# A change to a kernel

A Trainium2 kernel in raw Bass. Each change is traced through the code before it is run; then its result is given, and at the end why.

## The inputs

From the reference program:

~~~python
kernel_name = 'mk_seq_postln_d1_jaxref_r8_2de4f1'
_drawn_inputs = setup_inputs
def setup_inputs(seed: int=0):
    np.random.seed(seed)
    _w = jnp.asarray
    def _L0_attn_setup():
        import jax, jax.numpy as jnp
        import numpy as np
        B, S, D = (8, 512, 128)
        H, DK, DV, L = (8, 64, 64, 32)
        key = jax.random.key(seed)
        ks = jax.random.split(key, 6)
        x = jax.random.normal(ks[0], (B, S, D), dtype=jnp.float32)
        sd = 1.0 / np.sqrt(D)
        Wq = jax.random.normal(ks[1], (D, H * DK), dtype=jnp.float32) * sd
        Wk = jax.random.normal(ks[2], (D, H * DK), dtype=jnp.float32) * sd
        Wv = jax.random.normal(ks[3], (D, H * DV), dtype=jnp.float32) * sd
        betas = jax.random.normal(ks[4], (1, H, 1, DV), dtype=jnp.float32)
        Wo = jax.random.normal(ks[5], (H * DV, D), dtype=jnp.float32) * (1.0 / np.sqrt(H * DV))
        return {'x': x, 'Wq': Wq, 'Wk': Wk, 'Wv': Wv, 'betas': betas, 'Wo': Wo}
    _L0_attn_in = _L0_attn_setup()
    def _L0_ffn_setup():
        import jax, jax.numpy as jnp
        import numpy as np
        B, S, H, F, E = (4, 256, 128, 512, 8)
        key = jax.random.key(seed)
        ks = jax.random.split(key, 8)
        s = 1.0 / np.sqrt(H)
        sf = 1.0 / np.sqrt(F)
        return {'x': jax.random.normal(ks[0], (B, S, H), jnp.float32), 'wr': jax.random.uniform(ks[1], (H, E), jnp.float32, -s, s), 'br': jax.random.uniform(ks[2], (E,), jnp.float32, -s, s), 'w1': jax.random.uniform(ks[3], (E, H, F), jnp.float32, -s, s), 'b1': jax.random.uniform(ks[4], (E, F), jnp.float32, -s, s), 'w2': jax.random.uniform(ks[5], (E, F, H), jnp.float32, -sf, sf), 'b2': jax.random.uniform(ks[6], (E, H), jnp.float32, -sf, sf)}
    _L0_ffn_in = _L0_ffn_setup()
    _d = {'L0_attn_x': _L0_attn_in['x'], 'L0_attn_Wq': _L0_attn_in['Wq'], 'L0_attn_Wk': _L0_attn_in['Wk'], 'L0_attn_Wv': _L0_attn_in['Wv'], 'L0_attn_betas': _L0_attn_in['betas'], 'L0_attn_Wo': _L0_attn_in['Wo'], 'L0_ffn_wr': _L0_ffn_in['wr'], 'L0_ffn_br': _L0_ffn_in['br'], 'L0_ffn_w1': _L0_ffn_in['w1'], 'L0_ffn_b1': _L0_ffn_in['b1'], 'L0_ffn_w2': _L0_ffn_in['w2'], 'L0_ffn_b2': _L0_ffn_in['b2']}
    _x0 = _d['L0_attn_x']
    _d['L0_attn_x'] = jax.random.normal(jax.random.fold_in(jax.random.key(seed), 1), (1, 2048, 128), dtype=_x0.dtype)
    del _x0
    return _d
def setup_inputs(seed=0):
    import zlib
    import numpy as np
    out = dict(_drawn_inputs(seed))
    spreads = {}
    factors = {'L0_ffn_b1': 3.144}
    for name, (base, spread) in spreads.items():
        noise = np.random.default_rng([zlib.crc32(name.encode()), seed]).standard_normal(out[name].shape)
        drawn = base * np.exp(spread * noise) if base else spread * noise
        out[name] = jnp.asarray(drawn.astype(out[name].dtype))
    for name, factor in factors.items():
        out[name] = (out[name] * factor).astype(out[name].dtype)
    return out
~~~

## The kernel

This version passes the check below. Parts that the changes do not touch are left out, as marked.

~~~python
from contextlib import ExitStack
import concourse.bass as bass
from concourse import mybir
ALU = mybir.AluOpType
ACT = mybir.ActivationFunctionType
AX_X = mybir.AxisListType.X
F32 = mybir.dt.float32
I32 = mybir.dt.int32
U32 = mybir.dt.uint32
P = 128
EPS = 1e-5
def build_program(nc, x, wq, wk, wv, betas, wo, wr, br, w1, b1, w2, b2, out):
    _, S, D = x.shape
    H, DV = betas.shape[1], betas.shape[3]
    DK = wq.shape[1] // H
    L = 32
    E, _, F = w1.shape
    NT = S // P
    NP = H // 2
    HD = H * DV
    FC = F // P
    PL = P - L
    V1 = DV + 1
    NS = (S + E * (P - 1)) // P
    ROW = D + 1
    REGION = S
    DUMMY = E * REGION
    SCALE = 1.0 / float(DK) ** 0.5
    W1P = F + FC
    W2P = FC * D
    assert D == P and 2 * DK == P and DK == DV and P == 4 * L and HD == 512 and F == 512 and NT % 2 == 0
    assert S < 4096 and NS % 2 == 1
    routed = nc.dram_tensor("routed_rows", [DUMMY + P, ROW], F32).ap()
    with ExitStack() as ctx:
        def sb(name, shape, dt=F32):
            return ctx.enter_context(nc.sbuf_tensor(name, shape, dt))
        def sem(name):
            return ctx.enter_context(nc.semaphore(name))
        x_sb = sb("x_sb", [P, NT * D])
        wq_sb, wk_sb, wv_sb = sb("wq_sb", [P, 512]), sb("wk_sb", [P, 512]), sb("wv_sb", [P, 512])
        wo_sb = sb("wo_sb", [P, NP, D])
        wr_sb = sb("wr_sb", [P, E])
        w1_sb = sb("w1_sb", [P, E * W1P])
        w2_sb = sb("w2_sb", [P, E * W2P])
        b2_sb = sb("b2_sb", [P, E * D])
        w1_v = w1_sb[:, :].rearrange("p (e n) -> p e n", e=E)
        w2_v = w2_sb[:, :].rearrange("p (e n) -> p e n", e=E)
        b1_rows = sb("b1_rows", [E * FC, P])
        gate, ungate = sb("gate", [P, HD]), sb("ungate", [P, HD])
        br_bc = sb("br_bc", [P, E])
        ident = sb("ident", [P, P])
        ones = sb("ones", [P, P])
        before = sb("before", [P, P])
        mask = sb("mask", [PL, PL])
        ids_i = sb("ids_i", [P, NT], I32)
        e_i = sb("e_i", [P, E], I32)
        e_f = sb("e_f", [P, E])
        base_f = sb("base_f", [P, E])
        fill = sb("fill", [P, NT, ROW], I32)
        xin = sb("xin", [P, 2, D])
        xT = sb("xT", [P, 2, L + P])
        qT, kT = sb("qT", [P, 2, NP, P]), sb("kT", [P, 2, NP, P])
        sqT, skT = sb("sqT", [P, 2, NP, P]), sb("skT", [P, 2, NP, P])
        q_exp, q_relu = sb("q_exp", [P, HD]), sb("q_relu", [P, HD])
# ... lines 65 to 80 left out
        mv = sb("mv", [P, 2, 2])
        var = sb("var", [P, 2, 1])
        rstd = sb("rstd", [P, 2, 1])
        mhalf, eps = sb("mhalf", [P, 1]), sb("eps", [P, 1])
        x1 = sb("x1", [P, 2, ROW])
        x1T = sb("x1T", [P, 2, P])
        score, cand = sb("score", [P, E]), sb("cand", [P, E])
        top, first = sb("top", [P, 1]), sb("first", [P, 1])
        oh = sb("oh", [P, 2, E])
        cum = sb("cum", [P, E])
        place, place_oh, place_f = sb("place", [P, E]), sb("place_oh", [P, E]), sb("place_f", [P, 1])
        place_i = sb("place_i", [P, 2], I32)
        counts = sb("counts", [1, E])
# ... lines 94 to 107 left out
        xb, yr = sb("xb", [P, 2, D]), sb("yr", [P, 2, D])
        ob = sb("ob", [P, 4, D])
        bank = [ctx.enter_context(nc.psum_tensor(f"bank{i}", [P, 512], F32)) for i in range(8)]
        QB, KB, XB, AB, OB, TB = bank[0], bank[1], bank[2], bank[3:5], bank[5:7], bank[7]
        l_x0, l_x = sem("l_x0"), sem("l_x")
        l_wv, l_wqk, l_beta, l_late = sem("l_wv"), sem("l_wqk"), sem("l_beta"), sem("l_late")
        l_moe = sem("l_moe")
        filler, filled = sem("filler"), sem("filled")
        c_pool, c_id = sem("c_pool"), sem("c_id")
        c_dve, c_dve1 = sem("c_dve"), sem("c_dve1")
        g_exp, g_dve = sem("g_exp"), sem("g_dve")
# ... lines 119 to 127 left out
        n_done, sched = sem("n_done"), sem("sched")
# ... lines 129 to 132 left out
        sent = [sem(f"sent{i}") for i in range(4)]
        def counted(eng, t, lo, hi):
            if isinstance(t, int):
                return lambda d: t + d + 1
            held = {d: eng.snap(t + (d + 1)) for d in range(lo, hi + 1)}
            return lambda d: held[d]
        def wait(eng, semaphore, value):
            if isinstance(value, int) and value <= 0:
                return
            eng.wait_ge(semaphore, value)
        def token_slots(eng, slot):
            for t in range(-1, 4):
                slot(t, t % 2, None)
            with eng.Fori(2, (NT - 2) // 2) as i:
                for u in range(2):
                    slot(eng.snap(i * 2 + u), u, i)
            for t in range(NT - 2, NT + 2):
                slot(t, t % 2, None)
        def tile_in(t, d):
            return not isinstance(t, int) or 0 <= t + d < NT
        def stored_value(t, u, i):
            if i is None:
                return 16 * ((t - 3) // 2 + 1)
            return i * 16 + (16 * u - 16)
        def in_moe(k):
            return 0 <= k < NS
        def turns(k):
            return 16 * (k // 4 + 1)
        def set_block(copy, b, u):
            q = (b + 3) % 4 * L
            return copy(pT[L * b:L * b + L, u, :, q:q + L], pblk[q:q + L, u, :, :])
        block = ctx.enter_context(nc.Block())
        @block.sync
        def _(sp):
            xv = x.rearrange("a (t p) d -> p (a t) d", p=P)
            xd = x_sb[:, :].rearrange("p (t d) -> p t d", d=D)
            def load_x(lo, hi, semaphore):
                sp.dma_start(xd[0:PL, lo:hi], xv[L:P, lo:hi]).then_inc(semaphore, 16)
                sp.dma_start(xd[PL:P, lo:hi], xv[0:L, lo:hi]).then_inc(semaphore, 16)
            load_x(0, 2, l_x0)
            sp.dma_start(wq_sb[:, :], wq).then_inc(l_wqk, 16)
            sp.dma_start(wk_sb[:, :], wk).then_inc(l_wqk, 16)
            load_x(2, NT, l_x)
            sp.dma_start(w1_v[:, :, 0:F], w1.rearrange("e h f -> h e f")).then_inc(l_moe, 16)
            for e in range(E):
                sp.dma_start(w2_v[:, e, 0:FC * D].rearrange("p (c n) -> p c n", c=FC),
                             w2[e].rearrange("(c p) n -> p c n", p=P)).then_inc(l_moe, 16)
            sp.wait_ge(filler, 2)
            for e in range(E):
                sp.dma_start(routed[e * REGION:(e + 1) * REGION, :].rearrange("(p j) c -> p (j c)", p=P).bitcast(I32),
                             fill[:, :, :].rearrange("p j c -> p (j c)")).then_inc(filled, 16)
            sp.dma_start(routed[DUMMY:DUMMY + P, :].bitcast(I32), fill[:, 0, :]).then_inc(filled, 16)
            sp.wait_ge(stored[0], 16 * (NT // 2))
            sp.wait_ge(stored[1], 16 * (NT // 2))
            sp.wait_ge(sched, 13)
            for k in range(NS):
                row = sp.value_load(row_i[0:1, k:k + 1], min_val=0, max_val=DUMMY)
                wait(sp, got[k % 4], turns(k - 4))
                sp.dma_start(xg[:, k * ROW:(k + 1) * ROW], routed[bass.ds(row, P), :]).then_inc(got[k % 4], 16)
        @block.gpsimd
        def _(pool):
            nc.gpsimd.memset(ones[:, :], 1.0).then_inc(c_pool, 1)
            nc.gpsimd.memset(ident[:, :], 0.0).then_inc(c_pool, 1)
            pool.wait_ge(c_pool, 2)
            nc.gpsimd.affine_select(out=ident[:, :], in_=ident[:, :], compare_op=ALU.not_equal, fill=1.0, base=0,
                                    pattern=[[-1, P]], channel_multiplier=1).then_inc(c_id, 1)
            pool.wait_ge(l_x0, 32)
            nc.gpsimd.tensor_copy(xin[:, 0, :], x_sb[:, 0:D]).then_inc(s["xin_ready"], 1)
            nc.gpsimd.affine_select(out=before[:, :], in_=ones[:, :], compare_op=ALU.is_gt, fill=0.0, base=0,
                                    pattern=[[1, P]], channel_multiplier=-1).then_inc(c_id, 1)
            nc.gpsimd.iota(ids_i[:, :], [[P, NT]], base=L, channel_multiplier=1).then_inc(c_id, 1)
            pool.wait_ge(c_id, 3)
            nc.gpsimd.iota(ids_i[PL:P, :], [[P, NT]], base=0, channel_multiplier=1).then_inc(c_id, 1)
            pool.wait_ge(c_id, 4)
            nc.gpsimd.iota(e_i[:, :], [[1, E]], base=0, channel_multiplier=0).then_inc(c_id, 1)
            nc.gpsimd.iota(seq_i[:, 0:NT], [[P, NT]], base=0, channel_multiplier=0).then_inc(c_id, 1)
            nc.gpsimd.iota(seq_i[:, NT:NT + NS], [[1, NS]], base=0, channel_multiplier=0).then_inc(c_id, 1)
            nc.gpsimd.affine_select(out=upto[:, :, :], in_=ones[0:1, 0:E * E].rearrange("p (a b) -> p a b", a=E),
                                    compare_op=ALU.is_ge, fill=0.0, base=0, pattern=[[1, E], [-1, E]],
                                    channel_multiplier=0).then_inc(c_id, 1)
            nc.gpsimd.iota(fill[:, :, D:ROW], [[0, NT]], base=4096, channel_multiplier=0).then_inc(filler, 1)
            def slot(t, u, i):
                n = counted(pool, t, -3, 1)
                w = 1 - u
                if tile_in(t, 1) and not (isinstance(t, int) and t < 0):
                    if isinstance(t, int) and t == 1:
                        pool.wait_ge(l_x, 32)
                    wait(pool, s["xT_done"], n(-1))
                    nc.gpsimd.tensor_copy(xin[:, w, :], x_sb[:, bass.ds((t + 1) * D, D)]).then_inc(s["xin_ready"], 1)
                if tile_in(t, -1):
                    wait(pool, stored[w], stored_value(t, u, i))
                    nc.gpsimd.tensor_copy(x1[:, w, D:ROW].bitcast(I32), ids_i[:, bass.ds(t - 1, 1)])
                    pool.wait_ge(s["mv_ready"], n(-1))
                    nc.gpsimd.tensor_tensor(var[:, w, :], mv[:, w, 1:2], eps[:, :], ALU.add).then_inc(s["var_ready"], 1)
                    pool.wait_ge(s["var_ready"], n(-1))
                    nc.gpsimd.tensor_tensor(rstd[:, w, :], var[:, w, :], mhalf[:, :], ALU.pow) \
                        .then_inc(s["rstd_ready"], 1)
                if tile_in(t, -2):
                    pool.wait_ge(filled, 16 * (E + 1))
                    pool.wait_ge(s["slot_ready"], n(-2))
                    nc.gpsimd.indirect_dma_start(
                        out=routed, out_offset=bass.IndirectOffsetOnAxis(ap=place_i[:, u:u + 1], axis=0),
                        in_=x1[:, u, :], in_offset=None, bounds_check=DUMMY - 1, oob_is_err=False) \
                        .then_inc(stored[u], 16)
                    wait(pool, s["cum_ready"], n(-3))
                    nc.gpsimd.tensor_tensor(cum[:, :], cum[:, :], oh[:, u, :], ALU.add).then_inc(s["cum_ready"], 1)
                if tile_in(t, 1):
                    pool.wait_ge(s["v_ready"], n(1))
                    nc.gpsimd.tensor_tensor(vg[:, w, :, 0:DV], v[:, w, :].rearrange("p (h d) -> p h d", h=H),
                                            gate[:, :].rearrange("p (h d) -> p h d", h=H), ALU.mult) \
                        .then_inc(s["vg_ready"], 1)
            pool.wait_ge(c_id, 8)
            pool.wait_ge(c_dve, 3)
            pool.wait_ge(g_dve, 2)
            token_slots(pool, slot)
            for k in range(NS + 1):
                u = k % 2
                if in_moe(k):
                    pool.wait_ge(m["ymv_ready"], k + 1)
                    nc.gpsimd.tensor_tensor(var[:, u, :], mv[:, u, 1:2], eps[:, :], ALU.add).then_inc(m["yvar_ready"], 1)
                    pool.wait_ge(m["yvar_ready"], k + 1)
                    nc.gpsimd.tensor_tensor(rstd[:, u, :], var[:, u, :], mhalf[:, :], ALU.pow) \
                        .then_inc(m["yrstd_ready"], 1)
                if in_moe(k - 1):
                    pool.wait_ge(m["ob_ready"], k)
                    nc.gpsimd.indirect_dma_start(
                        out=out.rearrange("a s d -> (a s) d"),
# ... lines 260 to 262 left out
            for j in range(4):
                pool.wait_ge(sent[j], turns(NS - 1 - (NS - 1 - j) % 4))
        @block.scalar
        def _(act):
            act.dma_start(gate[:, :], betas.rearrange("a h b d -> (a b) (h d)").to_broadcast([P, HD])) \
                .then_inc(l_beta, 16)
            act.dma_start(wv_sb[:, :], wv).then_inc(l_wv, 16)
            act.dma_start(wo_sb[:, :, :], wo.rearrange("(c p) n -> p c n", p=P)).then_inc(l_late, 16)
            act.dma_start(wr_sb[:, :], wr).then_inc(l_late, 16)
            act.dma_start(br_bc[:, :], br.rearrange("(a e) -> a e", a=1).to_broadcast([P, E])).then_inc(l_late, 16)
            act.dma_start(b1_rows[:, :], b1.rearrange("e (c p) -> (e c) p", p=P)).then_inc(l_late, 16)
            act.dma_start(b2_sb[:, :], b2.rearrange("(a e) d -> a (e d)", a=1).to_broadcast([P, E * D])) \
                .then_inc(l_moe, 16)
            act.wait_ge(l_beta, 16)
            nc.scalar.activation(gate[:, :], gate[:, :], ACT.Exp, scale=-1.0).then_inc(g_exp, 1)
            def slot(t, u, i):
                n = counted(act, t, -1, 1)
                w = 1 - u
                if tile_in(t, 0):
                    for g in range(2):
                        act.wait_ge(s[f"s{g}_done"], n(0))
                        sv = (QB, KB)[g][:, :].rearrange("p (h j) -> p h j", h=4)
                        for b in range(4):
                            r = slice(L * b, L * b + L)
                            c = (b + 1) % 4 * L
                            last = nc.scalar.activation(sl[r, u, g:H:2, :], sv[r, :, c:c + L], ACT.Copy)
                    last.then_inc(s["sl_ready"], 1)
                if tile_in(t, -1):
                    act.wait_ge(s["attT_done"], n(-1))
                    nc.scalar.activation(attT[:, w, :, :].rearrange("p c n -> p (c n)"), TB[:, :], ACT.Copy) \
                        .then_inc(s["attT_ready"], 1)
                if tile_in(t, 0):
                    act.wait_ge(s["sub_ready"], n(0))
                    nc.scalar.activation(pe_[:, u, :, :], sl[:, u, :, :], ACT.Exp, scale=SCALE) \
                        .then_inc(s["exp_ready"], 1)
                    act.wait_ge(s["skt_done"], n(0))
                    nc.scalar.activation(sk[:, u, :], XB[:, :], ACT.Copy).then_inc(s["sk_tok_ready"], 1)
                if tile_in(t, 1):
                    act.wait_ge(s["xT_done"], n(1))
                    nc.scalar.activation(xT[:, w, L:L + P], XB[:, 0:P], ACT.Copy)
                    nc.scalar.activation(xT[:, w, 0:L], XB[:, PL:P], ACT.Copy).then_inc(s["xT_ready"], 1)
                    act.wait_ge(s["v_done"], n(1))
                    nc.scalar.activation(v[:, w, :], XB[:, :], ACT.Copy).then_inc(s["v_ready"], 1)
                if tile_in(t, 0):
                    act.wait_ge(s["pblk_ready"], n(0))
                    for b in (2, 3):
                        last = set_block(lambda o, a: nc.scalar.activation(o, a, ACT.Copy), b, u)
                    last.then_inc(s["pT2_ready"], 1)
                if tile_in(t, 1):
                    for c, src, raw, ex, re in (("q", QB, qT, q_exp, q_relu), ("k", KB, kT, k_exp, k_relu)):
                        act.wait_ge(s[f"{c}_done"], n(1))
                        nc.scalar.activation(raw[:, w, :, :].rearrange("p c n -> p (c n)"), src[:, :], ACT.Copy)
                        nc.scalar.activation(ex[:, :], src[:, :], ACT.Exp)
                        nc.scalar.activation(re[:, :], src[:, :], ACT.Relu).then_inc(s[f"{c}_ready"], 1)
                if tile_in(t, -1):
                    act.wait_ge(s["x1T_done"], n(-1))
                    nc.scalar.activation(x1T[:, w, :], TB[:, 0:P], ACT.Copy).then_inc(s["x1T_ready"], 1)
            token_slots(act, slot)
            act.wait_ge(sched, 13)
            act.wait_ge(l_moe, 16 * (E + 2))
            act.wait_ge(b1_ready, 1)
            for k in range(-2, NS):
                u, w = k % 2, 1 - k % 2
                if in_moe(k + 1):
                    act.wait_ge(m["xgt_done"], k + 2)
                    nc.scalar.activation(xgT[:, w, :], (XB, TB)[w][:, 0:P], ACT.Copy).then_inc(m["xgT_ready"], 1)
                if in_moe(k):
                    act.wait_ge(m["h_done"], k + 1)
                    wait(act, m["y_done"], k - 1)
                    for c in range(FC):
                        last = nc.scalar.activation(hT[:, u, c, :], bank[u][:, c * P:(c + 1) * P], ACT.Gelu,
                                                    bias=w1s[:, u, F + c:F + c + 1])
                    last.then_inc(m["gelu_ready"], 1)
                if in_moe(k + 2):
                    e = act.value_load(exp_i[0:1, k + 2:k + 3], min_val=0, max_val=E - 1)
                    wait(act, m["gelu_ready"], k + 1)
                    nc.scalar.activation(w1s[:, u, :], w1_sb[:, bass.ds(e * W1P, W1P)], ACT.Copy) \
                        .then_inc(m["w1s_ready"], 1)
        @block.tensor
        def _(pe):
            def half(h):
                return slice(DK * (h % 2), DK * (h % 2) + DK)
            pe.wait_ge(c_id, 1)
            pe.wait_ge(l_wv, 16)
            pe.wait_ge(l_wqk, 32)
            def slot(t, u, i):
                n = counted(pe, t, -3, 1)
                w = 1 - u
# ... lines 351 to 364 left out
                            last.then_inc(s[f"s{g}_done"], 1)
                if tile_in(t, -2):
                    pe.wait_ge(s["x1T_ready"], n(-2))
                    nc.tensor.matmul(TB[:, 256:256 + E], x1T[:, u, :], wr_sb[:, :], start=True, stop=True) \
                        .then_inc(s["rt_done"], 1)
                if tile_in(t, -1):
                    pe.wait_ge(s["att_ready"], n(-1))
                    wait(pe, s["score_ready"], n(-2))
                    for p in range(NP):
                        last = nc.tensor.transpose(TB[:, p * P:(p + 1) * P], att[:, w, p * P:(p + 1) * P], ident[:, :])
                    last.then_inc(s["attT_done"], 1)
                if tile_in(t, 0):
                    pe.wait_ge(s["sk_ready"], n(0))
                    wait(pe, s["mem_ready"], n(-1))
                    for h in range(H):
                        p, g = h // 2, h % 2
                        last = nc.tensor.matmul(AB[g][0:PL, p * PL:(p + 1) * PL], skT[half(h), u, p, 0:PL],
                                                sqT[half(h), u, p, 0:PL], start=True, stop=True)
                        if p == NP - 1:
                            last.then_inc(s[f"a{g}_done"], 1)
                    pe.wait_ge(s["v_ready"], n(0))
                    for p in range(NP):
                        last = nc.tensor.transpose(XB[:, p * P:(p + 1) * P], skT[:, u, p, :], ident[:, :])
                    last.then_inc(s["skt_done"], 1)
                if tile_in(t, -1):
                    if isinstance(t, int) and t == 1:
                        pe.wait_ge(l_late, 64)
                    pe.wait_ge(s["attT_ready"], n(-1))
                    for p in range(NP):
# ... lines 394 to 396 left out
                if tile_in(t, -2):
                    pe.wait_ge(s["oh_ready"], n(-2))
                    pe.wait_ge(s["a_ready"], NT if isinstance(t, int) and t >= NT else n(0))
                    wait(pe, s["cum_ready"], n(-3))
                    nc.tensor.matmul(AB[0][:, 0:E], before[:, :], oh[:, u, :], start=True, stop=False)
                    nc.tensor.matmul(AB[0][:, 0:E], ones[:, :], cum[:, :], start=False, stop=True) \
                        .then_inc(s["rank_done"], 1)
                def next_x():
                    pe.wait_ge(s["xin_ready"], n(1))
                    wait(pe, s["sk_tok_ready"], n(0))
                    nc.tensor.transpose(XB[:, 0:P], xin[:, w, :], ident[:, :]).then_inc(s["xT_done"], 1)
                if tile_in(t, 0):
                    pe.wait_ge(s["a_ready"], n(0))
                    pe.wait_ge(s["vg_ready"], n(0))
                    wait(pe, s["mem_ready"], n(-1))
                    for g in range(2):
                        for q in range(2):
# ... lines 414 to 423 left out
                    next_x()
                if tile_in(t, 1):
                    pe.wait_ge(s["xT_ready"], n(1))
                    nc.tensor.matmul(XB[:, :], xT[:, w, 0:P], wv_sb[:, :], start=True, stop=True).then_inc(s["v_done"], 1)
                    wait(pe, s["sl_ready"], n(0))
                    for c, dst, wt, o in (("q", QB, wq_sb, L), ("k", KB, wk_sb, 0)):
                        for p in range(NP):
                            last = nc.tensor.matmul(dst[:, p * P:(p + 1) * P], wt[:, p * P:(p + 1) * P], xT[:, w, o:o + P],
                                                    start=True, stop=True)
                        last.then_inc(s[f"{c}_done"], 1)
                if tile_in(t, -1):
                    pe.wait_ge(s["x1_ready"], n(-1))
                    nc.tensor.transpose(TB[:, 0:P], x1[:, w, 0:D], ident[:, :]).then_inc(s["x1T_done"], 1)
                if tile_in(t, 0):
                    pe.wait_ge(s["sk_tok_ready"], n(0))
                    wait(pe, s["place_ready"], n(-2))
                    for p in range(NP):
                        last = nc.tensor.matmul(AB[p // 2][:, (p % 2) * 2 * V1:(p % 2 + 1) * 2 * V1],
                                                sk[:, u, p * P:(p + 1) * P],
                                                vg[:, u, 2 * p:2 * p + 2, :].rearrange("p h d -> p (h d)"),
                                                start=True, stop=True)
                    last.then_inc(s["u_done"], 1)
            token_slots(pe, slot)
            pe.wait_ge(s["cum_ready"], NT)
            nc.tensor.matmul(TB[0:1, 0:E], ones[:, 0:1], cum[:, :], start=True, stop=True).then_inc(n_done, 1)
            nc.tensor.transpose(KB[:, 0:E * FC], b1_rows[:, :], ident[0:E * FC, 0:E * FC]).then_inc(b1_T, 1)
            pe.wait_ge(sched, 13)
            for k in range(-2, NS):
                u, w = k % 2, 1 - k % 2
                if in_moe(k + 2):
                    pe.wait_ge(got[(k + 2) % 4], turns(k + 2))
                    wait(pe, m["xgT_ready"], k + 1)
                    nc.tensor.transpose((XB, TB)[u][:, 0:P], xg[:, (k + 2) * ROW:(k + 2) * ROW + D], ident[:, :]) \
                        .then_inc(m["xgt_done"], 1)
# ... lines 458 to 464 left out
                if in_moe(k):
                    pe.wait_ge(m["gelu_ready"], k + 1)
                    pe.wait_ge(m["w2s_ready"], k + 1)
                    wait(pe, m["yr_ready"], k - 1)
                    for c in range(FC):
                        last = nc.tensor.matmul(OB[u][:, 0:D], hT[:, u, c, :], w2s[:, u, c * D:(c + 1) * D],
# ... lines 471 to 473 left out
        def _(dve):
            V = nc.vector
            V.memset(mhalf[:, :], -0.5).then_inc(c_dve1, 1)
            V.memset(eps[:, :], EPS).then_inc(c_dve1, 1)
            V.memset(pT[:, :, :, :], 0.0).then_inc(c_dve1, 1)
            V.memset(mem[:, :, :, :], 0.0).then_inc(c_dve1, 1)
            V.memset(cum[:, :], 0.0).then_inc(c_dve1, 1)
            V.memset(vg[:, :, :, DV:V1], 1.0).then_inc(c_dve1, 1)
            for b in range(3):
                V.memset(mask[L * b:L * b + L, L * b:PL], 1.0).then_inc(c_dve1, 1)
                if b > 0:
                    V.memset(mask[L * b:L * b + L, 0:L * b], 0.0).then_inc(c_dve1, 1)
            dve.wait_ge(c_dve1, 11)
            V.memset(mem[0:DK, 0, :, DV:V1], 1.0 / DK).then_inc(c_dve, 1)
            V.memset(mem[DK:P, 0, :, V1 + DV:2 * V1], 1.0 / DK).then_inc(c_dve, 1)
            V.memset(fill[:, :, 0:D], 0).then_inc(filler, 1)
            dve.wait_ge(g_exp, 1)
            V.tensor_scalar(ungate[:, :], gate[:, :], 1.0, None, ALU.add).then_inc(g_dve, 1)
            dve.wait_ge(g_dve, 1)
            V.reciprocal(gate[:, :], ungate[:, :]).then_inc(g_dve, 1)
            dve.wait_ge(g_dve, 2)
            V.tensor_scalar(ungate[:, :], gate[:, :], -1.0, 1.0, ALU.mult, ALU.add).then_inc(g_dve, 1)
            dve.wait_ge(c_id, 8)
            V.tensor_scalar(e_f[:, :], e_i[:, :], float(-E), None, ALU.add)
            V.tensor_copy(steps[:, :], seq_i[:, 0:NT])
            V.tensor_copy(tile_n[:, :], seq_i[:, NT:NT + NS])
            V.tensor_scalar(base_f[:, :], e_i[:, :], float(REGION), None, ALU.mult).then_inc(c_dve, 1)
            dve.wait_ge(c_dve, 3)
            dve.wait_ge(g_dve, 3)
            dve.wait_ge(l_x0, 32)
            dve.wait_ge(l_x, 32)
            def bc(ap, *shape):
                return ap.unsqueeze(2).to_broadcast(list(shape))
            def keep_earlier(g, u):
                return V.tensor_tensor(aT[:, u, g:H:2, :], AB[g][0:PL, 0:4 * PL].rearrange("p (h i) -> p h i", h=4),
                                       mask[:, :].unsqueeze(1).to_broadcast([PL, 4, PL]), ALU.mult)
            def slot(t, u, i):
                n = counted(dve, t, -2, 1)
                w = 1 - u
                def link(ins, name, d):
                    ins.then_inc(s[name], 1)
                    dve.wait_ge(s[name], n(d))
# ... lines 516 to 523 left out
                if pp:
                    if isinstance(t, int) and t == 2:
                        dve.wait_ge(l_late, 64)
                    dve.wait_ge(s["rt_done"], n(-2))
                    V.tensor_tensor(score[:, :], TB[:, 256:256 + E], br_bc[:, :], ALU.add).then_inc(s["score_ready"], 1)
                if cur:
                    dve.wait_ge(s["sl_ready"], n(0))
                    V.tensor_reduce(smax[:, :], sl[:, u, :, :], AX_X, ALU.max).then_inc(s["max_ready"], 1)
                if pp:
                    dve.wait_ge(s["score_ready"], n(-2))
                    V.tensor_reduce(top[:, :], score[:, :], AX_X, ALU.max).then_inc(s["top_ready"], 1)
                if cur:
                    dve.wait_ge(s["max_ready"], n(0))
# ... lines 537 to 604 left out
                def sigma(c, dst, ex, re):
                    dve.wait_ge(s[f"{c}_ready"], n(1))
                    return V.scalar_tensor_tensor(out=dst[:, w, :, :].rearrange("p c n -> p (c n)"), in0=ex[:, :],
                                                  scalar=1.0, in1=re[:, :], op0=ALU.min, op1=ALU.add)
# ... lines 609 to 623 left out
            def step(ins):
                did[0] += 1
                ins.then_inc(sched, 1)
                dve.wait_ge(sched, did[0])
            def row3(ap, shape, axis):
                return ap.unsqueeze(axis).to_broadcast([1, *shape])
# ... lines 630 to 672 left out
_INS = ['L0_attn_x', 'L0_attn_Wq', 'L0_attn_Wk', 'L0_attn_Wv', 'L0_attn_betas', 'L0_attn_Wo', 'L0_ffn_wr', 'L0_ffn_br',
        'L0_ffn_w1', 'L0_ffn_b1', 'L0_ffn_w2', 'L0_ffn_b2']
def kernel(**inputs):
# ... lines 676 to 681 left out
    for name in _INS:
        a = _np.ascontiguousarray(inputs[name])
        arrays[f"in_{name}"] = a
        args.append(nc.dram_tensor(f"in_{name}", a.shape, _mybir.dt.from_np(a.dtype), kind="ExternalInput").ap())
    shape = inputs['L0_attn_x'].shape
    args.append(nc.dram_tensor("out_0", shape, _mybir.dt.float32, kind="ExternalOutput").ap())
# ... lines 688 to 691 left out
~~~

## The check

Each version is built for the chip and then run in the instruction-level simulator with its race detector on. The run must end, and the outputs must be finite and agree with the reference within bounds. A version can fail by a data race, a semaphore race, a deadlock, NaN or inf, wrong values, a read of memory that it has not written, or a refusal by the build. The simulator fills memory that was never written with NaN and refuses most reads of bytes that still belong to an earlier tile.

## Change 1, to the kernel above

~~~diff
--- before.py
+++ after.py
@@ -6,7 +6,7 @@
 AX_X = mybir.AxisListType.X
 F32 = mybir.dt.float32
 I32 = mybir.dt.int32
-U32 = mybir.dt.uint32
+BF16 = mybir.dt.bfloat16
 P = 128
 EPS = 1e-5
 def build_program(nc, x, wq, wk, wv, betas, wo, wr, br, w1, b1, w2, b2, out):
@@ -28,6 +28,7 @@
     SCALE = 1.0 / float(DK) ** 0.5
     W1P = F + FC
     W2P = FC * D
+    WARM = 10
     assert D == P and 2 * DK == P and DK == DV and P == 4 * L and HD == 512 and F == 512 and NT % 2 == 0
     assert S < 4096 and NS % 2 == 1
     routed = nc.dram_tensor("routed_rows", [DUMMY + P, ROW], F32).ap()
@@ -51,6 +52,7 @@
         ident = sb("ident", [P, P])
         ones = sb("ones", [P, P])
         before = sb("before", [P, P])
+        before_h, ones_h = sb("before_h", [P, P], BF16), sb("ones_h", [P, P], BF16)
         mask = sb("mask", [PL, PL])
         ids_i = sb("ids_i", [P, NT], I32)
         e_i = sb("e_i", [P, E], I32)
@@ -81,13 +83,13 @@
         mv = sb("mv", [P, 2, 2])
         var = sb("var", [P, 2, 1])
         rstd = sb("rstd", [P, 2, 1])
-        mhalf, eps = sb("mhalf", [P, 1]), sb("eps", [P, 1])
+        mhalf, eps, one_col = sb("mhalf", [P, 1]), sb("eps", [P, 1]), sb("one_col", [P, 1])
         x1 = sb("x1", [P, 2, ROW])
         x1T = sb("x1T", [P, 2, P])
         score, cand = sb("score", [P, E]), sb("cand", [P, E])
         top, first = sb("top", [P, 1]), sb("first", [P, 1])
-        oh = sb("oh", [P, 2, E])
-        cum = sb("cum", [P, E])
+        oh = sb("oh", [P, 2, E], BF16)
+        cum = sb("cum", [P, E], BF16)
         place, place_oh, place_f = sb("place", [P, E]), sb("place_oh", [P, E]), sb("place_f", [P, 1])
         place_i = sb("place_i", [P, 2], I32)
         counts = sb("counts", [1, E])
@@ -108,9 +110,10 @@
         xb, yr = sb("xb", [P, 2, D]), sb("yr", [P, 2, D])
         ob = sb("ob", [P, 4, D])
         bank = [ctx.enter_context(nc.psum_tensor(f"bank{i}", [P, 512], F32)) for i in range(8)]
+        RB = 4 * P - E
         QB, KB, XB, AB, OB, TB = bank[0], bank[1], bank[2], bank[3:5], bank[5:7], bank[7]
         l_x0, l_x = sem("l_x0"), sem("l_x")
-        l_wv, l_wqk, l_beta, l_late = sem("l_wv"), sem("l_wqk"), sem("l_beta"), sem("l_late")
+        l_wq, l_wk, l_wv, l_beta, l_late = sem("l_wq"), sem("l_wk"), sem("l_wv"), sem("l_beta"), sem("l_late")
         l_moe = sem("l_moe")
         filler, filled = sem("filler"), sem("filled")
         c_pool, c_id = sem("c_pool"), sem("c_id")
@@ -169,10 +172,17 @@
             def load_x(lo, hi, semaphore):
                 sp.dma_start(xd[0:PL, lo:hi], xv[L:P, lo:hi]).then_inc(semaphore, 16)
                 sp.dma_start(xd[PL:P, lo:hi], xv[0:L, lo:hi]).then_inc(semaphore, 16)
-            load_x(0, 2, l_x0)
-            sp.dma_start(wq_sb[:, :], wq).then_inc(l_wqk, 16)
-            sp.dma_start(wk_sb[:, :], wk).then_inc(l_wqk, 16)
-            load_x(2, NT, l_x)
+            load_x(0, 1, l_x0)
+            sp.dma_start(wk_sb[:, :], wk).then_inc(l_wk, 16)
+            sp.wait_ge(l_wq, 16)
+            sp.wait_ge(l_wv, 16)
+            load_x(1, NT, l_x)
+            sp.dma_start(wo_sb[:, :, :], wo.rearrange("(c p) n -> p c n", p=P)).then_inc(l_late, 16)
+            sp.dma_start(wr_sb[:, :], wr).then_inc(l_late, 16)
+            sp.dma_start(br_bc[:, :], br.rearrange("(a e) -> a e", a=1).to_broadcast([P, E])).then_inc(l_late, 16)
+            sp.dma_start(b1_rows[:, :], b1.rearrange("e (c p) -> (e c) p", p=P)).then_inc(l_late, 16)
+            sp.dma_start(b2_sb[:, :], b2.rearrange("(a e) d -> a (e d)", a=1).to_broadcast([P, E * D])) \
+                .then_inc(l_moe, 16)
             sp.dma_start(w1_v[:, :, 0:F], w1.rearrange("e h f -> h e f")).then_inc(l_moe, 16)
             for e in range(E):
                 sp.dma_start(w2_v[:, e, 0:FC * D].rearrange("p (c n) -> p c n", c=FC),
@@ -196,8 +206,6 @@
             pool.wait_ge(c_pool, 2)
             nc.gpsimd.affine_select(out=ident[:, :], in_=ident[:, :], compare_op=ALU.not_equal, fill=1.0, base=0,
                                     pattern=[[-1, P]], channel_multiplier=1).then_inc(c_id, 1)
-            pool.wait_ge(l_x0, 32)
-            nc.gpsimd.tensor_copy(xin[:, 0, :], x_sb[:, 0:D]).then_inc(s["xin_ready"], 1)
             nc.gpsimd.affine_select(out=before[:, :], in_=ones[:, :], compare_op=ALU.is_gt, fill=0.0, base=0,
                                     pattern=[[1, P]], channel_multiplier=-1).then_inc(c_id, 1)
             nc.gpsimd.iota(ids_i[:, :], [[P, NT]], base=L, channel_multiplier=1).then_inc(c_id, 1)
@@ -210,12 +218,13 @@
             nc.gpsimd.affine_select(out=upto[:, :, :], in_=ones[0:1, 0:E * E].rearrange("p (a b) -> p a b", a=E),
                                     compare_op=ALU.is_ge, fill=0.0, base=0, pattern=[[1, E], [-1, E]],
                                     channel_multiplier=0).then_inc(c_id, 1)
+            nc.gpsimd.memset(fill[:, :, 0:D], 0).then_inc(filler, 1)
             nc.gpsimd.iota(fill[:, :, D:ROW], [[0, NT]], base=4096, channel_multiplier=0).then_inc(filler, 1)
             def slot(t, u, i):
                 n = counted(pool, t, -3, 1)
                 w = 1 - u
                 if tile_in(t, 1) and not (isinstance(t, int) and t < 0):
-                    if isinstance(t, int) and t == 1:
+                    if isinstance(t, int) and t == 0:
                         pool.wait_ge(l_x, 32)
                     wait(pool, s["xT_done"], n(-1))
                     nc.gpsimd.tensor_copy(xin[:, w, :], x_sb[:, bass.ds((t + 1) * D, D)]).then_inc(s["xin_ready"], 1)
@@ -234,8 +243,10 @@
                         out=routed, out_offset=bass.IndirectOffsetOnAxis(ap=place_i[:, u:u + 1], axis=0),
                         in_=x1[:, u, :], in_offset=None, bounds_check=DUMMY - 1, oob_is_err=False) \
                         .then_inc(stored[u], 16)
-                    wait(pool, s["cum_ready"], n(-3))
-                    nc.gpsimd.tensor_tensor(cum[:, :], cum[:, :], oh[:, u, :], ALU.add).then_inc(s["cum_ready"], 1)
+                    if not (isinstance(t, int) and t == NT + 1):
+                        wait(pool, s["cum_ready"], n(-3))
+                        wait(pool, s["rank_done"], n(-2))
+                        nc.gpsimd.tensor_tensor(cum[:, :], cum[:, :], oh[:, u, :], ALU.add).then_inc(s["cum_ready"], 1)
                 if tile_in(t, 1):
                     pool.wait_ge(s["v_ready"], n(1))
                     nc.gpsimd.tensor_tensor(vg[:, w, :, 0:DV], v[:, w, :].rearrange("p (h d) -> p h d", h=H),
@@ -264,17 +275,12 @@
                 pool.wait_ge(sent[j], turns(NS - 1 - (NS - 1 - j) % 4))
         @block.scalar
         def _(act):
+            act.dma_start(wq_sb[:, :], wq).then_inc(l_wq, 16)
             act.dma_start(gate[:, :], betas.rearrange("a h b d -> (a b) (h d)").to_broadcast([P, HD])) \
                 .then_inc(l_beta, 16)
             act.dma_start(wv_sb[:, :], wv).then_inc(l_wv, 16)
-            act.dma_start(wo_sb[:, :, :], wo.rearrange("(c p) n -> p c n", p=P)).then_inc(l_late, 16)
-            act.dma_start(wr_sb[:, :], wr).then_inc(l_late, 16)
-            act.dma_start(br_bc[:, :], br.rearrange("(a e) -> a e", a=1).to_broadcast([P, E])).then_inc(l_late, 16)
-            act.dma_start(b1_rows[:, :], b1.rearrange("e (c p) -> (e c) p", p=P)).then_inc(l_late, 16)
-            act.dma_start(b2_sb[:, :], b2.rearrange("(a e) d -> a (e d)", a=1).to_broadcast([P, E * D])) \
-                .then_inc(l_moe, 16)
-            act.wait_ge(l_beta, 16)
-            nc.scalar.activation(gate[:, :], gate[:, :], ACT.Exp, scale=-1.0).then_inc(g_exp, 1)
+            act.wait_ge(c_pool, 1)
+            nc.scalar.activation(q_exp[:, 0:1], ones[:, 0:1], ACT.Exp).then_inc(g_exp, 1)
             def slot(t, u, i):
                 n = counted(act, t, -1, 1)
                 w = 1 - u
@@ -297,23 +303,32 @@
                         .then_inc(s["exp_ready"], 1)
                     act.wait_ge(s["skt_done"], n(0))
                     nc.scalar.activation(sk[:, u, :], XB[:, :], ACT.Copy).then_inc(s["sk_tok_ready"], 1)
+                def take_v():
+                    act.wait_ge(s["v_done"], n(1))
+                    nc.scalar.activation(v[:, w, :], XB[:, :], ACT.Copy).then_inc(s["v_ready"], 1)
                 if tile_in(t, 1):
                     act.wait_ge(s["xT_done"], n(1))
                     nc.scalar.activation(xT[:, w, L:L + P], XB[:, 0:P], ACT.Copy)
                     nc.scalar.activation(xT[:, w, 0:L], XB[:, PL:P], ACT.Copy).then_inc(s["xT_ready"], 1)
-                    act.wait_ge(s["v_done"], n(1))
-                    nc.scalar.activation(v[:, w, :], XB[:, :], ACT.Copy).then_inc(s["v_ready"], 1)
                 if tile_in(t, 0):
+                    if tile_in(t, 1):
+                        take_v()
                     act.wait_ge(s["pblk_ready"], n(0))
                     for b in (2, 3):
                         last = set_block(lambda o, a: nc.scalar.activation(o, a, ACT.Copy), b, u)
                     last.then_inc(s["pT2_ready"], 1)
+                else:
+                    if tile_in(t, 1):
+                        act.wait_ge(l_beta, 16)
+                        nc.scalar.activation(gate[:, :], gate[:, :], ACT.Exp, scale=-1.0).then_inc(g_exp, 1)
                 if tile_in(t, 1):
                     for c, src, raw, ex, re in (("q", QB, qT, q_exp, q_relu), ("k", KB, kT, k_exp, k_relu)):
                         act.wait_ge(s[f"{c}_done"], n(1))
                         nc.scalar.activation(raw[:, w, :, :].rearrange("p c n -> p (c n)"), src[:, :], ACT.Copy)
                         nc.scalar.activation(ex[:, :], src[:, :], ACT.Exp)
                         nc.scalar.activation(re[:, :], src[:, :], ACT.Relu).then_inc(s[f"{c}_ready"], 1)
+                    if not tile_in(t, 0):
+                        take_v()
                 if tile_in(t, -1):
                     act.wait_ge(s["x1T_done"], n(-1))
                     nc.scalar.activation(x1T[:, w, :], TB[:, 0:P], ACT.Copy).then_inc(s["x1T_ready"], 1)
@@ -343,8 +358,8 @@
             def half(h):
                 return slice(DK * (h % 2), DK * (h % 2) + DK)
             pe.wait_ge(c_id, 1)
-            pe.wait_ge(l_wv, 16)
-            pe.wait_ge(l_wqk, 32)
+            for _ in range(WARM):
+                nc.tensor.matmul(TB[:, 0:P], ident[:, :], ident[:, :], start=True, stop=True)
             def slot(t, u, i):
                 n = counted(pe, t, -3, 1)
                 w = 1 - u
@@ -365,11 +380,10 @@
                             last.then_inc(s[f"s{g}_done"], 1)
                 if tile_in(t, -2):
                     pe.wait_ge(s["x1T_ready"], n(-2))
-                    nc.tensor.matmul(TB[:, 256:256 + E], x1T[:, u, :], wr_sb[:, :], start=True, stop=True) \
+                    nc.tensor.matmul(AB[1][:, RB:RB + E], x1T[:, u, :], wr_sb[:, :], start=True, stop=True) \
                         .then_inc(s["rt_done"], 1)
                 if tile_in(t, -1):
                     pe.wait_ge(s["att_ready"], n(-1))
-                    wait(pe, s["score_ready"], n(-2))
                     for p in range(NP):
                         last = nc.tensor.transpose(TB[:, p * P:(p + 1) * P], att[:, w, p * P:(p + 1) * P], ident[:, :])
                     last.then_inc(s["attT_done"], 1)
@@ -398,13 +412,24 @@
                     pe.wait_ge(s["oh_ready"], n(-2))
                     pe.wait_ge(s["a_ready"], NT if isinstance(t, int) and t >= NT else n(0))
                     wait(pe, s["cum_ready"], n(-3))
-                    nc.tensor.matmul(AB[0][:, 0:E], before[:, :], oh[:, u, :], start=True, stop=False)
-                    nc.tensor.matmul(AB[0][:, 0:E], ones[:, :], cum[:, :], start=False, stop=True) \
+                    nc.tensor.matmul(AB[0][:, 0:E], before_h[:, :], oh[:, u, :], start=True, stop=False)
+                    nc.tensor.matmul(AB[0][:, 0:E], ones_h[:, :], cum[:, :], start=False, stop=True) \
                         .then_inc(s["rank_done"], 1)
+                    if isinstance(t, int) and t == NT + 1:
+                        nc.tensor.matmul(TB[0:1, 0:E], ones_h[:, 0:1], oh[:, u, :], start=True, stop=False)
+                        nc.tensor.matmul(TB[0:1, 0:E], ones_h[:, 0:1], cum[:, :], start=False, stop=True) \
+                            .then_inc(n_done, 1)
                 def next_x():
-                    pe.wait_ge(s["xin_ready"], n(1))
-                    wait(pe, s["sk_tok_ready"], n(0))
-                    nc.tensor.transpose(XB[:, 0:P], xin[:, w, :], ident[:, :]).then_inc(s["xT_done"], 1)
+                    if tile_in(t, 0):
+                        pe.wait_ge(s["xin_ready"], n(0))
+                        pe.wait_ge(s["sk_tok_ready"], n(0))
+                        rows = xin[:, w, :]
+                    else:
+                        pe.wait_ge(l_x0, 32)
+                        rows = x_sb[:, 0:D]
+                    nc.tensor.transpose(XB[:, 0:P], rows, ident[:, :]).then_inc(s["xT_done"], 1)
+                def next_v():
+                    nc.tensor.matmul(XB[:, :], xT[:, w, 0:P], wv_sb[:, :], start=True, stop=True).then_inc(s["v_done"], 1)
                 if tile_in(t, 0):
                     pe.wait_ge(s["a_ready"], n(0))
                     pe.wait_ge(s["vg_ready"], n(0))
@@ -424,13 +449,19 @@
                     next_x()
                 if tile_in(t, 1):
                     pe.wait_ge(s["xT_ready"], n(1))
-                    nc.tensor.matmul(XB[:, :], xT[:, w, 0:P], wv_sb[:, :], start=True, stop=True).then_inc(s["v_done"], 1)
-                    wait(pe, s["sl_ready"], n(0))
+                    if tile_in(t, 0):
+                        next_v()
+                        pe.wait_ge(s["sl_ready"], n(0))
                     for c, dst, wt, o in (("q", QB, wq_sb, L), ("k", KB, wk_sb, 0)):
+                        if not tile_in(t, 0):
+                            pe.wait_ge((l_wq, l_wk)[c == "k"], 16)
                         for p in range(NP):
                             last = nc.tensor.matmul(dst[:, p * P:(p + 1) * P], wt[:, p * P:(p + 1) * P], xT[:, w, o:o + P],
                                                     start=True, stop=True)
                         last.then_inc(s[f"{c}_done"], 1)
+                    if not tile_in(t, 0):
+                        pe.wait_ge(l_wv, 16)
+                        next_v()
                 if tile_in(t, -1):
                     pe.wait_ge(s["x1_ready"], n(-1))
                     nc.tensor.transpose(TB[:, 0:P], x1[:, w, 0:D], ident[:, :]).then_inc(s["x1T_done"], 1)
@@ -444,8 +475,6 @@
                                                 start=True, stop=True)
                     last.then_inc(s["u_done"], 1)
             token_slots(pe, slot)
-            pe.wait_ge(s["cum_ready"], NT)
-            nc.tensor.matmul(TB[0:1, 0:E], ones[:, 0:1], cum[:, :], start=True, stop=True).then_inc(n_done, 1)
             nc.tensor.transpose(KB[:, 0:E * FC], b1_rows[:, :], ident[0:E * FC, 0:E * FC]).then_inc(b1_T, 1)
             pe.wait_ge(sched, 13)
             for k in range(-2, NS):
@@ -475,6 +504,8 @@
             V = nc.vector
             V.memset(mhalf[:, :], -0.5).then_inc(c_dve1, 1)
             V.memset(eps[:, :], EPS).then_inc(c_dve1, 1)
+            V.memset(one_col[:, :], 1.0).then_inc(c_dve1, 1)
+            V.memset(ones_h[:, :], 1.0).then_inc(c_dve1, 1)
             V.memset(pT[:, :, :, :], 0.0).then_inc(c_dve1, 1)
             V.memset(mem[:, :, :, :], 0.0).then_inc(c_dve1, 1)
             V.memset(cum[:, :], 0.0).then_inc(c_dve1, 1)
@@ -483,17 +514,17 @@
                 V.memset(mask[L * b:L * b + L, L * b:PL], 1.0).then_inc(c_dve1, 1)
                 if b > 0:
                     V.memset(mask[L * b:L * b + L, 0:L * b], 0.0).then_inc(c_dve1, 1)
-            dve.wait_ge(c_dve1, 11)
+            dve.wait_ge(c_dve1, 13)
             V.memset(mem[0:DK, 0, :, DV:V1], 1.0 / DK).then_inc(c_dve, 1)
             V.memset(mem[DK:P, 0, :, V1 + DV:2 * V1], 1.0 / DK).then_inc(c_dve, 1)
-            V.memset(fill[:, :, 0:D], 0).then_inc(filler, 1)
-            dve.wait_ge(g_exp, 1)
+            dve.wait_ge(g_exp, 2)
             V.tensor_scalar(ungate[:, :], gate[:, :], 1.0, None, ALU.add).then_inc(g_dve, 1)
             dve.wait_ge(g_dve, 1)
             V.reciprocal(gate[:, :], ungate[:, :]).then_inc(g_dve, 1)
             dve.wait_ge(g_dve, 2)
             V.tensor_scalar(ungate[:, :], gate[:, :], -1.0, 1.0, ALU.mult, ALU.add).then_inc(g_dve, 1)
             dve.wait_ge(c_id, 8)
+            V.tensor_copy(before_h[:, :], before[:, :])
             V.tensor_scalar(e_f[:, :], e_i[:, :], float(-E), None, ALU.add)
             V.tensor_copy(steps[:, :], seq_i[:, 0:NT])
             V.tensor_copy(tile_n[:, :], seq_i[:, NT:NT + NS])
@@ -525,7 +556,7 @@
                     if isinstance(t, int) and t == 2:
                         dve.wait_ge(l_late, 64)
                     dve.wait_ge(s["rt_done"], n(-2))
-                    V.tensor_tensor(score[:, :], TB[:, 256:256 + E], br_bc[:, :], ALU.add).then_inc(s["score_ready"], 1)
+                    V.tensor_tensor(score[:, :], AB[1][:, RB:RB + E], br_bc[:, :], ALU.add).then_inc(s["score_ready"], 1)
                 if cur:
                     dve.wait_ge(s["sl_ready"], n(0))
                     V.tensor_reduce(smax[:, :], sl[:, u, :, :], AX_X, ALU.max).then_inc(s["max_ready"], 1)
~~~

### Trace

1. The hunks in order.
- `U32` goes and `BF16` comes. `WARM = 10`.
- `before_h`, `ones_h` (bf16) and `one_col` are new. `oh` and `cum` become bf16.
- `RB = 4 * P - E` = 504. `l_wqk` splits into `l_wq` and `l_wk`.
- SP: x tile 0 is loaded alone, wq moves to ACT, two waits come, and wo, wr, br, b1 and b2 move here.
- Pool: the prologue `xin` copy goes, the memset of `fill` comes, the `l_x` wait moves to t = 0. The `cum` add gains a `rank_done` wait and is skipped at t = NT+1.
- ACT: a small Exp into `q_exp`; the gate Exp moves into slot -1; `take_v` moves.
- PE: warm matmuls into TB; router output moves to `AB[1][:, 504:512]`; the `score_ready` wait goes; bf16 rank matmuls; the count moves to slot NT+1; `next_x` and `next_v` change.
- DVE: two memsets, the count 13, `g_exp` 2, the `before_h` copy, the score source.

2. Sizes: S = 2048, NT = 16, E = 8. Do the memset counts agree? `c_dve1` gets mhalf, eps, one_col, ones_h, pT, mem, cum, vg (8), then mask 3 + 2 = 5, so 13. `c_dve` keeps two memsets plus `base_f`, so 3. `filler` gets two increments, both from Pool, and SP waits for 2; the two writes cover columns 0:128 and 128:129. `one_col` has no printed reader. Whether a left-out line names `U32` cannot be seen.

3. DMA counts. `l_x0`: one `load_x` is two DMAs, 32. `l_x`: 32. `l_late`: wo, wr, br, b1 = 64. `l_moe`: b2, w1 and 8 of w2 = 160 = 16 * (E + 2). Each wait is for the full total of its semaphore, so partial DMA completions cannot meet it early. `sp.wait_ge(l_wq, 16)` and `l_wv` depend on ACT DMAs issued before any ACT wait, so no cycle forms.

4. Slot -1 on PE. Is x tile 0 present? `pe.wait_ge(l_x0, 32)` precedes the transpose of `x_sb[:, 0:D]`. ACT waits `xT_done` 1, fills `xT[:, 0]`, and increments `xT_ready`. PE then waits `l_wq`, writes QB, waits `l_wk`, writes KB, waits `l_wv` and writes XB. The XB overwrite comes after `xT_ready` 1, hence after both ACT reads. ACT takes the gate Exp, then q, then k, then `take_v`; PE produces in that same order, so neither waits on something behind itself.

5. The gate. ACT increments `g_exp` with the small Exp and again with the gate Exp. DVE waits for 2. Both increments come from ACT, whose queue is strict FIFO per the Trainium skill's TensorE page. The `l_beta` wait precedes the in-place Exp. DVE's prologue then gives `g_dve` 2 to Pool. ACT slot -1 and PE slot -1 need only each other and DMAs, so DVE waiting on `g_exp` cannot close a cycle. The small Exp reads `ones` after `c_pool` 1, the first Pool memset. Its `q_exp[:, 0:1]` is rewritten by ACT before `q_ready`.

6. `xin`. Pool at t = 0 waits `l_x` 32, copies tile 1 into `xin[:, 1]`, and `xin_ready` becomes 1. PE at t = 0 waits `n(0)` = 1. At t = 7 Pool copies tile 8 and the count is 8; PE waits for 8. At t = 14 the count is 15 and PE waits for 15. Overwrite: Pool at t = 2 writes `xin[:, 1]` after `xT_done` 2, the transpose of tile 1. At t = 1 it fills the unused `xin[:, 0]`. The index shift is consistent.

7. `take_v` for t >= 0 stands before the `pblk_ready` wait, as the old lines did; at t = 15 `tile_in(t, 1)` is false and it is skipped. The gate Exp's branch at t = 16 and 17 is also skipped by `tile_in(t, 1)`. The order for tiles 1 to 15 is thus unchanged.

8. bf16 counts. `oh` is 0 or 1, `cum` per partition at most 15, and `before_h` and `ones_h` are 0 or 1; bf16 holds all of these exactly and PSUM accumulates in fp32. Both operands of each matmul are bf16. Who writes `before_h` first? DVE copies it after `c_id` 8, ahead of the `base_f` increment and the DVE wait on `c_dve` 3; PE reads it after `oh_ready`, a later increment. `ones_h` is covered by `c_dve1` 13. The left-out DVE lines that write and read `oh` now meet bf16; their form cannot be seen.

9. Final count. At t = 17, u = 1, `oh[:, 1]` is tile 15. PE has waited `cum_ready` n(-3) = 15, so `cum` holds tiles 0 to 14, and the sum is complete. Pool no longer adds there, so `cum` is stable under the read. The TB write follows `x1T_ready` n(-2) = 16, the last ACT read of TB. Middle trip t = 8: Pool adds tile 6 after `rank_done` 7, whose PE increment waits on `cum_ready` 6, `oh_ready` 7 and `a_ready` 9. `cum_ready` 6 is from the previous trip, so this likely ends too.

10. Warm matmuls write `TB[:, 0:P]` after `c_id` 1. `ident` is Pool's first `c_id` increment. The next TB writes are PE's own, in program order, and nothing reads the warm result.

11. Router columns. Do other AB[1] contents reach 504? The a matmuls end at 4 * 96 = 384, the u matmuls at 4 * 65 = 260. No overlap. Is a score overwritten before DVE reads it? The next router write, slot t+1, waits `x1T_ready` n(-2), which follows the x1T transpose of slot t, which waited `x1_ready` n(-1). The score read is near the top of DVE's slot t; the line incrementing `x1_ready` is left out, and its data need attT and the wo product, which come later. The bytes look ordered. The removed `score_ready` wait guarded TB[256:264], which no longer holds the score.

12. The bank as a whole. Could PE write bank 4 while DVE reads it? The router matmul comes before `wait(pe, s["mem_ready"], n(-1))`, so at t = 2 it can stand beside DVE's read of tile 1's u product; and the a matmuls can stand beside the score read. The Trainium skill's PSUM page says two engines in one bank and quadrant collide even at disjoint columns. The printed waits (`x1T_ready`, `att_ready`, `sk_ready`, `mem_ready`) do not show the order, while their increments sit in left-out lines (partly left out: kernel, slot). This stays open, neither closed nor proven.

13. `start=True` of the router clears bits over bank 4. Groups there are single matmuls with start and stop, so no open sum is lost. The rank group is in bank 3.

14. Weighing. The semaphore counts, first writes and final count that the printed lines show check out. The riskiest new access is `AB[1][:, RB:RB + E]`: its bytes are disjoint from all other AB uses, and reuse is held by `pe.wait_ge(s["x1T_ready"], n(-2))`. The remaining danger is a bank conflict with DVE, which would be the first failure if the unseen waits leave it open. The forecast is a pass, with that reservation.

Verdict before the run: it passes the check (chance of passing: 62 in 100).

### Result

The version failed with a data race.

~~~text
PsumBankConflict: PSUM bank conflict (core 0): PE WRITE(bank4) and the earlier DVE READ(bank4) both use PSUM bank 4, partitions 0-31, and nothing orders them: the earlier instruction is DVE instruction #71 and engine PE is only synchronized with DVE instructions through #67.
Prior Instruction I-2906 : DVE TensorTensor out=[dt.float32@mem_set+260:[[1040, 64], [130, 2], [1, 65]]] in=[dt.float32@bank4_set:[[512, 64], [130, 2], [1, 65]], dt.float32@mem_set+780:[[1040, 64], [130, 2], [1, 65]]] op=AluOpType.add 
Current Instruction I-1871 :  PE Matmult wait:S[x1T_ready]>=1 out=[dt.float32@bank4_set+504:[[512, 128], [1, 8]]] in=[dt.float32@wr_sb_set:[[8, 128], [1, 8]], dt.float32@x1T_set:[[256, 128], [1, 128]]] start_tensor_calc=True stop_tensor_calc=True tile_size=(128, 128) tile_position=(0, 0)  update:S[rt_done]++1
~~~

## Trying a fix

Step 12 left this open: at t = 2 the router write at bank4_set+504, after `x1T_ready` 1, meets DVE #71's read of tile 1's u product. `mem_ready` may lack a 16th count for t = 16, so the router returns to `TB`, with the `score_ready` wait it needs.

~~~diff
--- before.py
+++ after.py
@@ -111,5 +111,4 @@
         ob = sb("ob", [P, 4, D])
         bank = [ctx.enter_context(nc.psum_tensor(f"bank{i}", [P, 512], F32)) for i in range(8)]
-        RB = 4 * P - E
         QB, KB, XB, AB, OB, TB = bank[0], bank[1], bank[2], bank[3:5], bank[5:7], bank[7]
         l_x0, l_x = sem("l_x0"), sem("l_x")
@@ -381,8 +380,9 @@
                 if tile_in(t, -2):
                     pe.wait_ge(s["x1T_ready"], n(-2))
-                    nc.tensor.matmul(AB[1][:, RB:RB + E], x1T[:, u, :], wr_sb[:, :], start=True, stop=True) \
+                    nc.tensor.matmul(TB[:, 256:256 + E], x1T[:, u, :], wr_sb[:, :], start=True, stop=True) \
                         .then_inc(s["rt_done"], 1)
                 if tile_in(t, -1):
                     pe.wait_ge(s["att_ready"], n(-1))
+                    wait(pe, s["score_ready"], n(-2))
                     for p in range(NP):
                         last = nc.tensor.transpose(TB[:, p * P:(p + 1) * P], att[:, w, p * P:(p + 1) * P], ident[:, :])
@@ -557,5 +557,5 @@
                         dve.wait_ge(l_late, 64)
                     dve.wait_ge(s["rt_done"], n(-2))
-                    V.tensor_tensor(score[:, :], AB[1][:, RB:RB + E], br_bc[:, :], ALU.add).then_inc(s["score_ready"], 1)
+                    V.tensor_tensor(score[:, :], TB[:, 256:256 + E], br_bc[:, :], ALU.add).then_inc(s["score_ready"], 1)
                 if cur:
                     dve.wait_ge(s["sl_ready"], n(0))
~~~

No router access touches bank 4 any more. In `TB` the write follows ACT's x1T read through `x1T_ready`, and the attT transposes follow DVE's score read through `score_ready`, as in the passing kernel. The new count matmul at t = 17 also writes `TB`, but only after `oh_ready` 16, which depends on the last score. What remains is a later fault that this early race hid, likely in the bf16 counts or the prologue. Chance of passing: 83 in 100.

The patched version passed the check.

The pass confirms that the conflict on bank 4 is gone and shows no second fault; the patched version was not run on a chip. The patch cures the fault by taking the router out of bank 4. It gives up that move and the removal of the `score_ready` wait before the attT transposes. The doubt about a 16th `mem_ready` count is a guess at left-out lines.

## Why change 1 failed

The deciding rule is in the Trainium skill's PSUM page: order two engines by bank and quadrant, not by column. Before the change the router wrote bank 7, so PE's first entry into bank 4 in a slot was the a matmuls, behind `wait(pe, s["mem_ready"], n(-1))`. By that page an actual overlap on a chip raises `PSUM_COLLISION` and may corrupt the read, so the harm is real, though dependent on timing.

The trace in hindsight. Step 12 named this pair, then left it open because some increments are not printed, and step 14 forecast a pass. It counts the increments of its listed waits among the left-out lines, but that of `x1T_ready` is printed, on ACT's copy into `x1T`. The printed order was enough to lean the other way. Slot 1 prints the x1T transpose before the u matmuls, so `x1T_ready` 1 cannot cover their reader. Slot 2 prints the router before `wait(pe, s["mem_ready"], n(-1))`, the printed wait for that reader. `att_ready` and `sk_ready`, listed among the waits, also come after the router and could not protect it.

Step 14's "reuse is held by" the `x1T_ready` wait settles at most the bytes, not the bank.

Step 12's second suspicion, a matmuls beside the score read, was not reported in the failing run. The patched version excludes it, because the score no longer lies in bank 4. The counts 13, 160 and 384 recheck correctly.

To carry over. When a matmul output moves into a PSUM bank that another product already uses, take every read or write of that bank by another engine in the quadrants that the matmul writes. A wait, a chain of waits or a draining barrier of both engines must order each one before or after the moved matmul. Then check the same for the reads of the moved output against other engines' accesses to those quadrants of the bank. Disjoint columns do not replace this order.
